# Transformer layer: normalised 16-head attention and block-quantised gated feed-forward

A Trainium2 kernel in raw Bass, and a series of changes to it. Each change is traced through the code, then its result is given.

The kernel runs 34 rounds. A full round projects queries, keys and values for the next head pair, computes scores, exponentials and value products for the current pair, and finishes the previous pair, with feed-forward steps set between. Every engine has its own instruction stream, and the tensor, scalar, vector and GPSIMD engines walk the same four units `k` of eight slots `s`; the `JOBS` table gives each small job a PSUM bank and its places on the tensor, scalar and vector engines. Bank `MB` is `mb`, while `X0` and `X1` are `sm_banks[2]` and `sm_banks[3]`, shared with the score maxima. Counting semaphores order the engines: for example `s_mx` counts maxima, `s_lo` low parts of keys and queries, `s_pv` value products and `s_x2` the additions of the "o" jobs to the residual `x2`.

## The inputs

The reference program's inputs, by name, type and shape:

~~~text
L0_attn_x: float32 [4, 1024, 128]
L0_attn_Wq: float32 [1024, 128]
L0_attn_Wk: float32 [1024, 128]
L0_attn_Wv: float32 [1024, 128]
L0_attn_Wo: float32 [128, 1024]
L0_attn_bo: float32 [128]
L0_ffn_w_gate: float32 [352, 128]
L0_ffn_w_up: float32 [352, 128]
L0_ffn_w_down: float32 [128, 352]
~~~

## The kernel

This version passes the check below. Parts that the changes do not touch are left out, as marked.

~~~python
import math
from contextlib import ExitStack
import concourse.bass as bass
from concourse import mybir
F32 = mybir.dt.float32
F32R = mybir.dt.float32r
BF16 = mybir.dt.bfloat16
F16 = mybir.dt.float16
U32 = mybir.dt.uint32
ALU = mybir.AluOpType
ACT = mybir.ActivationFunctionType
AX = mybir.AxisListType
P = 128
B, N, DIM = 4, 1024, 128
HEADS, DH = 16, 64
FF = 352
PAIRS = HEADS // 2
NPAIR = B * PAIRS
TILES = B * N // P
TB = N // P
HALF = N // 2
JT = N // P
IT = HALF // P
SLOTS = JT
QB = 16
FFC = [(0, 128), (128, 128), (256, 96)]
SCALE = float(DH) ** -0.5
LN_EPS = 1e-5
SM_EPS = 1e-10
LIFT = 64.0
MAX_UNIT = 1024.0
TINY = 2.0 ** -126
EPS_LIFTED = SM_EPS * math.exp(SCALE * LIFT)
VC = 1 + DH
MAGIC_HALF = 1.5 * 2.0 ** 22
EXPONENT = 0x7F800000
MB, X0, X1 = range(3)
JOBS = [("m", MB, (0, 0), (0, 1), (0, 0)), ("k0", X0, (0, 1), (0, 2), (0, 2)), ("k1", MB, (0, 2), (0, 3), (0, 3)),
        ("q0", MB, (0, 4), (0, 5), (0, 5)), ("q1", X0, (0, 5), (0, 6), (0, 6)),
        ("m", MB, (1, 0), (1, 1), (1, 0)), ("t0", X1, (1, 1), (1, 2), None), ("x", MB, (1, 3), (1, 4), None),
        ("o0", X0, (1, 5), None, (1, 6)), ("t1", X1, (1, 5), (1, 6), None), ("h0", MB, (1, 6), (1, 7), None),
        ("m", MB, (2, 0), (2, 1), (2, 0)), ("g0", X0, (2, 1), (2, 2), (2, 2)), ("h1", X1, (2, 1), (2, 2), None),
        ("w0", X1, (2, 1), (2, 2), None), ("w2", X1, (2, 1), (2, 2), None), ("u0", X1, (2, 2), None, (2, 3)),
        ("o1", MB, (2, 3), None, (2, 4)), ("d", X0, (2, 5), None, (2, 6)), ("n0", X0, (2, 5), (2, 6), (2, 6)),
        ("m", MB, (3, 0), (3, 1), (3, 0)), ("g1", X0, (3, 1), (3, 2), (3, 2)), ("w1", X1, (3, 1), (3, 2), None),
        ("n1", X1, (3, 1), (3, 2), (3, 2)), ("u1", X1, (3, 2), None, (3, 3)), ("v0", MB, (3, 3), (3, 4), (3, 4)),
        ("v1", X0, (3, 5), (3, 6), (3, 6))]
ON_PE, ON_ACT, ON_DVE = 2, 3, 4
AT_ROOT, AT_STATS, AT_NORM = (2, 3), (2, 2), (2, 5)
AT_X, AT_X_END = ((2, 7), (3, 2), (3, 3), (3, 6)), ((0, 2), (0, 6))
AT_H_BEGIN, AT_H = ((3, 6),), ((0, 2), (0, 3), (0, 6), (1, 2), (1, 3))
AT_LN_STATS, AT_LN_MEAN, AT_LN = ((1, 2), (1, 6)), (1, 7), ((1, 2), (1, 4), (2, 0), (2, 2))
AT_W = ((1, 2), (1, 2), (1, 4), (1, 6), (1, 6), (1, 6))
AT_W2 = ((2, 2), (2, 2), (2, 4), (2, 6), (2, 6), (2, 6))
W_QUANT = ((5, AT_W), (7, AT_W2), (8, AT_W))
AT_W_LIFT = {AT_W: (1, 5), AT_W2: (2, 5)}
AT_X_LIFT, AT_H_LIFT = (3, 5), (0, 5)
FIRST_FFN = PAIRS + 1
EARLY = (B - 1) * TB
TWOS = EARLY // 2
VALUES = {1: ((0, 0),), 2: ((0, 1),), 3: ((0, 2),), 4: ((1, 0),), 5: ((0, 3),), 6: ((1, 1),), 7: ((1, 2), (1, 3))}
W_TURNS = ((1, 0), (0, 0), (2, 0), (2, 1), (1, 1), (0, 1))
def wait(eng, sem, n):
    if isinstance(n, int) and n <= 0:
        return
    eng.wait_ge(sem, n)
def flags(r):
    return 2 <= r <= NPAIR + 1, 1 <= r <= NPAIR, r < NPAIR
def ffn_two(r, stage):
    at = r - FIRST_FFN - stage
    return at // 2 if at >= 0 and at % 2 == 0 and at // 2 < TWOS else None
# ... lines 72 to 95 left out
def job_ready(g, r, n):
    def of(r, last=len(JOBS)):
        return sum(1 for m in range(last) if JOBS[m][1] == JOBS[n][1] and runs(r, m))
    return sum(of(a) for a in range(r)) + of(r) * (g - r) + of(r, n + 1)
def has_max(r, k):
    prev, cur, nxt = flags(r)
    return cur if k < 2 else nxt
# ... lines 103 to 117 left out
def jobs_at(engine, r, k, s):
    return [n for n, job in enumerate(JOBS) if job[engine] == (k, s) and runs(r, n)]
def build(nc, x, wq, wk, wv, wo, bo, w_gate, w_up, w_down, out):
    with ExitStack() as ctx:
        def sb(name, shape, dt=F32):
            return ctx.enter_context(nc.sbuf_tensor(name, shape, dt))
        def psum(name, shape):
            return ctx.enter_context(nc.psum_tensor(name, shape, F32))
        def sem(name):
            return ctx.enter_context(nc.semaphore(name))
# ... lines 128 to 155 left out
        w_inv = sb("w_inv", [P, 3, PAIRS])
        wT = [sb(f"wT_{part}", [P, 3, PAIRS, P], F16) for part in ("high", "low")]
        wo_s = sb("wo_s", [P, PAIRS, DIM])
        v = [sb(f"v{n}", [P, JT, 2, 2 + 2 * DH], F16) for n in range(2)]
        probs = [sb(f"probs{n}", [P, JT, HALF]) for n in range(2)]
        p_low = [sb(f"p_low{n}", [P, JT, HALF], F16) for n in range(2)]
        w_raw = probs[0][:, 0:6, :].rearrange("p a (b d) -> p (a b) d", d=DIM).rearrange("p (m a) d -> p m a d", m=3)
        negm = [sb(f"negm{n}", [P, IT]) for n in range(2)]
        m_high = [sb(f"m_high{n}", [IT, P], F16) for n in range(2)]
        m_low = [sb(f"m_low{n}", [IT, P], F16) for n in range(2)]
        den = sb("den", [P, 2, IT])
        rden = sb("rden", [P, 2, IT])
        o_raw = [sb(f"o_raw{n}", [P, IT, VC]) for n in range(2)]
        o_n = [sb(f"o_n{n}", [P, TB, 2 * DH]) for n in range(2)]
        oT = sb("oT", [P, N])
        st_pair = psum("st", [P, 2, HALF])
        st = [st_pair[:, n, :] for n in range(2)]
        sm = psum("sm", [P, 4, 512])
        sm_banks = [sm[:, n, :] for n in range(4)]
        ob = psum("ob", [P, 512])
        mb = [psum("mb", [P, 512]), sm_banks[2], sm_banks[3]]
        s_x = [sem(f"x_loaded{b}") for b in range(B)]
        s_c = sem("consts_loaded")
        s_id = sem("ident_made")
        s_hf = sem("ln_consts_made")
# ... lines 181 to 228 left out
        def output_of(g, q, k):
            pq, pk = (q, k - 2) if k >= 2 else (1 - q, k + 2)
            return 4 * (g - 1) + k - 2, pq, pk // 2, (pk % 2) * IT
# ... lines 232 to 254 left out
        def rounds(eng, body):
            def alone(r):
                body(r, r, (r + 1) % 2)
            for r in range(NPAIR + 2):
                alone(r)
        @block.sync
        def _(sp):
# ... lines 262 to 269 left out
            def round_(g, r, q):
                prev, cur, nxt = flags(r)
                def place_max(k):
                    head, half = (k + 1) // 2 % 2, (k + 1) % 2
                    n, u = 2 * (q if k < 3 else 1 - q) + head, (k + 1) % 2
                    wait(sp, s_mr, 4 * (g - 1) + k + 2)
                    for part, rows in enumerate((m_high, m_low)):
                        sp.dma_start(q_hm[n][part:part + 1, half * HALF:(half + 1) * HALF]
                                     .rearrange("a (t i) -> a t i", t=IT), rows[u][:, :]).then_inc(s_md[u], 16)
                if r == 0:
                    sp.wait_ge(s_qz, 4)
                if cur:
                    place_max(0)
                if nxt:
                    n = 2 * (1 - q)
                    wait(sp, s_hi, 4 * g + 2)
                    for h in range(2):
                        high = k_parts[0][h * DH:(h + 1) * DH, :]
                        sp.dma_start(k_hh[n + h][0:DH, :], high).then_inc(s_dkh[h], 16)
                        sp.dma_start(k_hh[n + h][DH:P, :], high).then_inc(s_dkh[h], 16)
                    wait(sp, s_lo, 4 * g + 2)
                    for h in range(2):
                        sp.dma_start(k_l1[n + h][DH:P, :], k_parts[1][h * DH:(h + 1) * DH, :]).then_inc(s_dkl[h], 16)
                if cur:
                    place_max(1)
                if nxt:
                    wait(sp, s_hi, 4 * g + 4)
                    for h in range(2):
                        high = q_parts[0][h * DH:(h + 1) * DH, :]
                        sp.dma_start(q_hl[n + h][0:DH, :], high).then_inc(s_dqh[h], 16)
                        if r:
                            sp.dma_start(q_hm[n + h][DH:P, :], high).then_inc(s_dqh[h], 16)
                    wait(sp, s_lo, 4 * g + 4)
                    for h in range(2):
                        sp.dma_start(q_hl[n + h][DH:P, :], q_parts[1][h * DH:(h + 1) * DH, :]).then_inc(s_dql[h], 16)
                if cur:
                    place_max(2)
                if ffn_two(r, 2) is not None:
                    ffn.store(sp, out_t, s_out, x2, ffn_two(r, 2))
                if nxt:
                    place_max(3)
# ... lines 311 to 313 left out
        def _(pool):
# ... lines 315 to 321 left out
            for n in range(4):
                pool.memset(k_l1[n][0:DH, :].bitcast(F32), 0.0).then_inc(s_kz, 1)
            for n in range(4):
                pool.memset(q_hm[n][0:DH, :].bitcast(F32), 0.0).then_inc(s_qz, 1)
            ffn.constants(pool)
            pool.wait_ge(s_hf, 3)
            def root(b):
                pool.wait_ge(s_dl, 3 * b + 3)
                pool.tensor_tensor(var_eps[:, :], mv[:, :, 1], eps[:, :], ALU.add).then_inc(s_rs, 1)
                pool.wait_ge(s_rs, 4 * b + 1)
                pool.tensor_tensor(rstd[:, :], var_eps[:, :], half[:, :], ALU.pow).then_inc(s_rs, 1)
# ... lines 333 to 335 left out
            def bias(b):
                pool.wait_ge(s_xn, 4 * (b + 1))
                pool.tensor_tensor(x2[:, b, :, :], x2[:, b, :, :],
                                   bo_b[:, :].unsqueeze(1).to_broadcast([P, TB, DIM]), ALU.add).then_inc(s_bo, 1)
            root(0)
            def scale_w(m, a, b):
                return pool.tensor_tensor(w_raw[:, m, a:b, :], w_raw[:, m, a:b, :],
                                          w_inv[:, m, a:b].unsqueeze(2).to_broadcast([P, b - a, DIM]), ALU.mult)
# ... lines 344 to 356 left out
            def round_(g, r, q):
                prev, cur, nxt = flags(r)
                for k in range(4):
                    for s in range(SLOTS):
                        if cur:
                            wait(pool, s_ex, 32 * (g - 1) + 8 * k + s + 1)
                            low_part(k % 2, s).then_inc(s_lp, 1)
                        if ffn_two(r, 0) is not None and (k, s) == AT_ROOT:
                            ffn.root(pool, ffn_two(r, 0))
                        if 1 <= r < 2 * B - 1 and r % 2 and (k, s) == AT_ROOT:
                            root((r + 1) // 2)
                        if 3 <= r < 2 * B and r % 2 and (k, s) == (3, SLOTS - 1):
                            bias(r // 2)
            def low_part(b, j):
                p = probs[b][:, j, :]
                return pool.tensor_tensor(p_low[b][:, j, :], p, p.bitcast(BF16)[:, 1::2], ALU.subtract)
# ... lines 373 to 375 left out
        def _(pe):
            pe.wait_ge(s_id, 2)
            def turn_x(bank, b, c):
                pe.wait_ge(s_xn, 4 * b + 2 * c + 2)
                for t in range(4):
                    last = pe.transpose(bank[:, t * P:(t + 1) * P], xn[:, 4 * c + t, :], ident[:, :])
                return last
            def turn_w(m, h, bank):
                for a in range(4):
                    last = pe.transpose(bank[:, a * P:(a + 1) * P], w_raw[:, m, 4 * h + a, :], ident[:, :])
                last.then_inc(s_wt, 1)
            pe.wait_ge(s_ks, 1)
            pe.transpose(sm_banks[0][0:PAIRS, 0:P], qk_scale[:, :], ident[:, :]).then_inc(s_kt, 1)
            turn_x(mb[X0], 0, 0).then_inc(s_xt, 1)
            pe.wait_ge(s_kh, 1)
            turn_w(1, 0, st[0])
            turn_x(mb[MB], 0, 1).then_inc(s_xt, 1)
            pe.wait_ge(s_ks, 4)
            pe.matmul(sm_banks[0][:, P:P + 2 * PAIRS], ones_8[:, :], head_diag[:, :, :].rearrange("c h a -> c (h a)"),
                      start=True, stop=True).then_inc(s_kt, 1)
            pe.wait_ge(s_ws[0], 1)
            turn_w(0, 0, st[1])
            def turn_rest():
                pe.wait_ge(s_we, 2)
                pe.wait_ge(s_ws[2], 1)
                turn_w(2, 0, st[0])
                turn_w(2, 1, st[1])
                pe.wait_ge(s_ws[1], 1)
                turn_w(1, 1, ob)
                pe.wait_ge(s_mr, 1)
                turn_w(0, 1, mb[MB])
            def of_pair(w, m, g):
                return w[:, m, bass.ds(g % PAIRS, 1), :].rearrange("p a n -> p (a n)")
            def of_batch(x, g, at, n):
                return x[:, bass.ds(g // PAIRS, 1), at:at + n].rearrange("p a n -> p (a n)")
            def job(name, g, r, q, n):
                bank = mb[JOBS[n][1]]
                c = int(name[1:] or 0)
                before = job_before(r, n)
                maxima = maxima_ahead(r, *JOBS[n][ON_PE]) if JOBS[n][1] != MB else None
                if maxima is not None and (before is None or maxima[1] > (r - before[1], *JOBS[before[0]][ON_PE])):
                    wait(pe, s_mx, maxima[0] + 1)
# ... lines 418 to 445 left out
                elif name[0] == "w":
                    last = ffn.turn_weights(pe, bank, c, ident)
                elif name[0] in "xguhd":
                    last = ffn.job(pe, name[0], c, bank, ffn_two(r, 2 if name[0] in "hd" else 1), ident)
                else:
                    unit = JOBS[n][ON_PE][0]
                    wait(pe, s_mx, 4 * (4 * (g - 1) + unit + 2))
                    last = pe.transpose(bank[0:IT, 0:P], negm[(unit + 1) % 2][:, :], ident[:, :])
                last.then_inc(mb_ready[JOBS[n][1]], 1)
            def round_(g, r, q):
                prev, cur, nxt = flags(r)
                if r == 1:
                    pe.wait_ge(s_init, 4)
                    pe.wait_ge(s_k1, 4)
                    pe.wait_ge(s_ws[3], 1)
                for k in range(4):
                    head, half = k // 2, k % 2
                    unit = 4 * (g - 1) + k
                    def scores(d):
                        n = 2 * q + 1 if k < 2 else 2 * (1 - q)
                        h = n % 2
                        if k % 2 == 0 and d == 0:
                            wait(pe, s_dkh[h], 32 * (g + (1 if k else 0)))
                            wait(pe, s_dqh[h], 32 * (g + (1 if k else 0)))
                        earlier = maxima_ahead(r, k, 4 * d - 1)
# ... lines 471 to 473 left out
                                wait(pe, *taken(last[0], g - last[1]))
                        for a in range(2):
                            pair = 4 * (unit + 2) + 2 * d + a
                            wait(pe, s_mx, pair - 1)
                            t = half * IT + 2 * d + a
                            for h, q_rows in enumerate((q_hl[n], q_hm[n])):
                                rows = slice(h * DH, (h + 1) * DH)
                                last = pe.matmul(sm_banks[2 * (1 - a) + h], q_rows[rows, t * P:(t + 1) * P],
                                                 k_hh[n][rows, h * 512:(h + 1) * 512], start=True, stop=True)
                            last.then_inc(s_sm, 2)
                    for s in range(SLOTS):
                        slot = 8 * k + s
                        if has_max(r, k) and s % 4 == 0:
                            scores(s // 4)
                        if cur:
                            n = 2 * q + head
                            if s == 0:
                                wait(pe, s_md[k % 2], 32 * (2 * (g - 1) + k // 2 + 1))
                                if half == 0:
                                    wait(pe, s_dkl[head], 16 * g)
                                    wait(pe, s_dql[head], 16 * g)
                            wait(pe, s_ex, 32 * (g - 1) + slot - 1)
                            pe.matmul(st[s % 2][:, :], k_hh[n][:, s * P:(s + 1) * P],
                                      q_hl[n][:, half * HALF:(half + 1) * HALF], start=True, stop=False)
                            pe.matmul(st[s % 2][:, :], k_l1[n][:, s * P:(s + 1) * P],
                                      q_hm[n][:, half * HALF:(half + 1) * HALF], start=False, stop=True
                                      ).then_inc(s_st, 1)
                        if prev if k == 0 else cur:
                            pq, ph = (1 - q, 1) if k == 0 else (q, (k - 1) // 2)
                            for low, t in VALUES.get(s, ()):
                                if (low, t) == (0, 0):
                                    wait(pe, s_ob, unit - 1)
                                    wait(pe, s_ex, 8 * unit)
                                    if k == 1:
                                        wait(pe, s_v, 2 * g)
                                if (low, t) == (1, 0):
                                    wait(pe, s_lp, JT * unit)
                                o = t * VC
                                for j in range(JT):
                                    v_j = v[pq][:, j, ph, :]
# ... lines 514 to 536 left out
        def _(act):
            def high_x(b, c, bank):
                nc.scalar.activation(xT[0][:, b, c * HALF:(c + 1) * HALF], bank[:, :], ACT.Copy).then_inc(s_xh, 1)
            def high_w(n):
                m, h = W_TURNS[n]
                act.wait_ge(s_wt, n + 1)
                nc.scalar.activation(wT[0][:, m, 4 * h:4 * h + 4, :].rearrange("p a n -> p (a n)"), w_banks[n][:, :],
                                     ACT.Copy).then_inc(s_wh, 1)
            act.wait_ge(s_vs, 5)
            for a in range(PAIRS):
# ... lines 547 to 554 left out
            def take(name, g, r, q, m):
# ... lines 556 to 558 left out
                if name[0] == "q":
                    wait(act, mb_ready[JOBS[m][1]], ready)
                    for h in range(2 * (1 - c)):
                        wait(act, s_dqh[h], 32 * g)
                    nc.scalar.activation(q_parts[0][:, cols], bank[:, :], ACT.Copy).then_inc(s_hi, 1)
                elif name[0] == "k":
                    if g == 0:
# ... lines 566 to 571 left out
                elif name[0] == "t":
                    wait(act, mb_ready[JOBS[m][1]], ready)
                    nc.scalar.activation(oT[:, cols], bank[:, :], ACT.Copy).then_inc(s_ot, 1)
                elif name[0] == "v":
                    wait(act, mb_ready[JOBS[m][1]], ready)
                    nc.scalar.activation(v[1 - q][:, 4 * c:4 * c + 4, :, 2:2 + DH],
                                         bank[:, :].rearrange("p (t h d) -> p t h d", t=4, h=2), ACT.Copy).then_inc(s_vh, 1)
                elif name[0] == "n":
                    wait(act, mb_ready[JOBS[m][1]], ready)
# ... lines 581 to 587 left out
                elif name[0] == "m":
                    wait(act, mb_ready[JOBS[m][1]], ready)
                    nc.scalar.activation(m_high[(JOBS[m][ON_PE][0] + 1) % 2][:, :], bank[0:IT, 0:P],
                                         ACT.Copy, scale=1.0 / MAX_UNIT).then_inc(s_mh, 1)
            def normed(b, c):
                act.wait_ge(s_rs, 4 * b + 4)
                if c == 0:
                    wait(act, s_xe, 2 * b)
                for t in range(2 * c, 2 * c + 2):
                    last = nc.scalar.activation(xn[:, t, :], x2[:, b, t, :], ACT.Identity, bias=nmr[:, t:t + 1],
                                                scale=rstd[:, t:t + 1])
                last.then_inc(s_xn, 1)
            def out_taken(g, q, k):
                at = output_of(g, q, k)[0]
                wait(act, s_pv, at + 1)
                nc.scalar.activation(o_raw[k % 2][:, :, :].rearrange("p t n -> p (t n)"), ob[:, 0:IT * VC], ACT.Copy
                                     ).then_inc(s_ob, 1)
            def round_(g, r, q):
                prev, cur, nxt = flags(r)
                for k in range(4):
                    unit = 4 * (g - 1) + k
                    for s in range(SLOTS):
                        if s == 0 and (prev if k < 2 else cur):
                            out_taken(g, q, k)
                        if 2 <= r <= 2 * (B - 1) and r % 2 == 0 and (k, s) in AT_LN:
                            normed(r // 2, AT_LN.index((k, s)))
                        ffn.beside_scalar(act, r, (k, s))
                        if ffn_two(r, 0) is not None and (k, s) == AT_NORM:
                            ffn.normed(act, x2, ffn_two(r, 0))
                        for n in jobs_at(ON_ACT, r, k, s):
                            take(JOBS[n][0], g, r, q, n)
                        if r == 0 and (k, s) == (1, 3):
                            wait(act, s_hi, 4)
                            for h in range(2):
                                act.dma_start(q_hm[h][DH:P, :], q_parts[0][h * DH:(h + 1) * DH, :]).then_inc(s_dqh[h], 16)
                        if r == 0 and (k, s) == (3, 3):
                            for n in range(2, 6):
                                high_w(n)
                        if cur:
                            wait(act, s_st, 32 * (g - 1) + 8 * k + s + 1)
                            if s == 0:
                                wait(act, s_pv, unit - 1)
                            pair, head = (g - 1) % PAIRS, k // 2
                            nc.scalar.activation(probs[k % 2][:, s, :], st[s % 2][:, :], ACT.Exp, bias=lift[:, 0:1],
                                                 scale=exp_scale[:, head, pair:pair + 1]).then_inc(s_ex, 1)
                        if s in (3, 4) and (prev if k < 2 else cur):
                            scaled(g, q, k, 2 * (s - 3))
            def scaled(g, q, k, first):
                at, pq, head, tile = output_of(g, q, k)
                wait(act, s_nr, at + 1)
                for t in range(first, first + 2):
                    last = nc.scalar.activation(o_n[pq][:, tile + t, head * DH:(head + 1) * DH], o_raw[k % 2][:, t, 1:VC],
                                                ACT.Copy, scale=rden[:, k % 2, t:t + 1])
                last.then_inc(s_on, 1)
            rounds(act, round_)
            ffn.scalar(act)
        @block.vector
        def _(dve):
            def ln_stats(b, c):
                if c == 0:
                    dve.wait_ge(s_x[b], 16)
                    wait(dve, s_dl, 3 * b)
                for t in range(4 * c, 4 * c + 4):
                    last = nc.vector.bn_stats(stats[:, t, :], x2[:, b, t, :])
                last.then_inc(s_dl, 1)
            def ln_mean(b):
                dve.wait_ge(s_dl, 3 * b + 2)
                wait(dve, s_xn, 4 * b)
                for t in range(TB):
                    last = nc.vector.bn_aggr(mv[:, t, :], stats[:, t, :])
                last.then_inc(s_dl, 1)
# ... lines 659 to 662 left out
                    last = nc.vector.tensor_scalar(xn[:, t, :], x2[:, b, t, :], mv[:, t, 0:1], rstd[:, t:t + 1],
                                                   ALU.subtract, ALU.mult)
                last.then_inc(s_xn, 1)
            def low_x(b, c, bank):
                high = xT[0][:, b, c * HALF:(c + 1) * HALF]
                dve.wait_ge(s_xh, 2 * b + c + 1)
                nc.vector.tensor_tensor(xT[1][:, b, c * HALF:(c + 1) * HALF], bank[:, :], high, ALU.subtract
                                        ).then_inc(s_xe, 1)
            nc.vector.memset(lift[:, :], SCALE * LIFT).then_inc(s_init, 1)
            nc.vector.memset(ones_8[:, :], 1.0).then_inc(s_init, 1)
            for n in range(2):
                nc.vector.memset(v[n][:, :, :, 1:2], 1.0).then_inc(s_init, 1)
            ln_stats(0, 0)
            ln_stats(0, 1)
            ln_mean(0)
            def top(m):
                dve.wait_ge(s_wl[m], 16)
                nc.vector.tensor_reduce(w_inv[:, m, :], w_raw[:, m, :, :], AX.X, ALU.max, apply_absolute_value=True
                                        ).then_inc(s_vs, 1)
            def scales(a, b, at):
                dve.wait_ge(s_vs, at)
                nc.vector.tensor_scalar(w_inv[:, a:b, :], w_inv[:, a:b, :], 2.0 ** -100, None, ALU.max).then_inc(s_vs, 1)
                dve.wait_ge(s_vs, at + 1)
                nc.vector.tensor_scalar(w_scale[:, a:b, :].bitcast(U32), w_inv[:, a:b, :].bitcast(U32), EXPONENT, None,
                                        ALU.bitwise_and).then_inc(s_vs, 1)
# ... lines 688 to 695 left out
            def head_tops():
                dve.wait_ge(s_kt, 1)
                nc.vector.tensor_reduce(head_top[:, :], sm_banks[0][0:PAIRS, 0:P].rearrange("a (h d) -> a h d", h=2),
                                        AX.X, ALU.max).then_inc(s_ks, 1)
                dve.wait_ge(s_ks, 2)
                nc.vector.tensor_scalar(head_top[:, :], head_top[:, :], TINY, None, ALU.max).then_inc(s_ks, 1)
# ... lines 702 to 713 left out
            def low_w(n):
                m, h = W_TURNS[n]
                dve.wait_ge(s_wh, n + 1)
                nc.vector.tensor_tensor(wT[1][:, m, 4 * h:4 * h + 4, :].rearrange("p a n -> p (a n)"), w_banks[n][:, :],
                                        wT[0][:, m, 4 * h:4 * h + 4, :].rearrange("p a n -> p (a n)"), ALU.subtract
                                        ).then_inc(s_we, 1)
# ... lines 720 to 728 left out
            def take(name, g, r, q, m):
                bank, c = mb[JOBS[m][1]], int(name[1:] or 0)
                cols = slice(c * HALF, (c + 1) * HALF)
                if name[0] == "q":
# ... lines 733 to 735 left out
                    nc.vector.tensor_tensor(q_parts[1][:, cols], bank[:, :], q_parts[0][:, cols], ALU.subtract
                                            ).then_inc(s_lo, 1)
                elif name[0] == "k":
                    wait(dve, s_hi, 4 * g + c + 1)
                    for h in range(2 * (1 - c)):
                        wait(dve, s_dkl[h], 16 * g)
                    nc.vector.scalar_tensor_tensor(out=k_parts[1][:, cols], in0=bank[:, :],
                                                   scalar=k_scale[:, g % PAIRS:g % PAIRS + 1], in1=k_parts[0][:, cols],
                                                   op0=ALU.mult, op1=ALU.subtract).then_inc(s_lo, 1)
                elif name[0] == "m":
                    u, number = (JOBS[m][ON_PE][0] + 1) % 2, 4 * (g - 1) + JOBS[m][ON_PE][0] + 2
                    wait(dve, s_mh, number)
                    nc.vector.scalar_tensor_tensor(out=m_low[u][:, :], in0=bank[0:IT, 0:P], scalar=1.0 / MAX_UNIT,
                                                   in1=m_high[u][:, :], op0=ALU.mult, op1=ALU.subtract).then_inc(s_mr, 1)
                elif name[0] == "v":
                    part = v[1 - q][:, 4 * c:4 * c + 4, :, :]
                    wait(dve, s_vh, 2 * g + c + 1)
                    nc.vector.tensor_tensor(part[:, :, :, 2 + DH:2 + 2 * DH], bank[:, :].rearrange("p (t h d) -> p t h d", t=4, h=2),
                                            part[:, :, :, 2:2 + DH], ALU.subtract).then_inc(s_v, 1)
                elif name[0] == "n":
                    low_x(r // 2, c, bank)
                elif name[0] in "gud":
                    wait(dve, mb_ready[JOBS[m][1]], job_ready(g, r, m))
                    ffn.take_vector(dve, name[0], c, bank, x2, ffn_two(r, 2 if name == "d" else 1))
                elif name[0] == "o":
                    dst = x2[:, bass.ds((g - 2) // PAIRS, 1), 4 * c:4 * c + 4, :].rearrange("p a t d -> p (a t d)")
                    wait(dve, mb_ready[JOBS[m][1]], job_ready(g, r, m))
                    if r <= 2 or r == FIRST_FFN:
                        dve.wait_ge(s_bo, 1 if r <= 2 else B)
                    wait(dve, s_x2, 2 * (g - 2) + c)
                    nc.vector.tensor_tensor(dst, dst, bank[:, :], ALU.add).then_inc(s_x2, 1)
            def reciprocals(g, q, k):
                at = output_of(g, q, k)[0]
                wait(dve, s_ob, at + 1)
                nc.vector.tensor_scalar(den[:, k % 2, :], o_raw[k % 2][:, :, 0], EPS_LIFTED, None, ALU.add).then_inc(s_dn, 1)
                wait(dve, s_dn, at + 1)
                nc.vector.reciprocal(rden[:, k % 2, :], den[:, k % 2, :]).then_inc(s_nr, 1)
            def round_(g, r, q):
                prev, cur, nxt = flags(r)
                for k in range(4):
                    unit = 4 * (g - 1) + k
                    for s in range(SLOTS):
                        if has_max(r, k) and s % 4 < 2:
                            pair = 4 * (unit + 2) + 2 * (s // 4) + s % 4
                            wait(dve, s_sm, 2 * (pair + 1))
                            banks = sm[:, 2 * (1 - s % 4):2 * (1 - s % 4) + 2, :]
                            nc.vector.tensor_reduce(negm[k % 2][:, pair % 4:pair % 4 + 1], banks.rearrange("p a n -> p (a n)"),
                                                    AX.X, ALU.max, negate=True).then_inc(s_mx, 1)
                        if s == 0 and (prev if k < 2 else cur):
                            reciprocals(g, q, k)
                        for n in jobs_at(ON_DVE, r, k, s):
                            take(JOBS[n][0], g, r, q, n)
                        if r == 0 and (k, s) == (3, 3):
                            for n in range(2, 6):
                                low_w(n)
                        if 1 <= r < 2 * B - 1 and r % 2:
                            if (k, s) in AT_LN_STATS:
                                ln_stats((r + 1) // 2, AT_LN_STATS.index((k, s)))
                            if (k, s) == AT_LN_MEAN:
                                ln_mean((r + 1) // 2)
                        for n, (at, places) in enumerate(W_QUANT):
                            for part, place in enumerate(places):
                                if r == at and (k, s) == place:
                                    ffn.quant_weights(dve, n, part)
                        ffn.beside_vector(dve, x2, r, (k, s))
                        if r == NPAIR + 1:
                            if (k, s) == (1, 7):
                                dve.wait_ge(s_x2, 2 * NPAIR - 1)
                                ffn.late_stats(dve, x2, 0)
                            if (k, s) == (2, 7):
                                dve.wait_ge(s_x2, 2 * NPAIR)
                                ffn.late_stats(dve, x2, 1)
                                dve.wait_ge(s_pv, 4 * NPAIR)
                                ffn.late_x(dve, x2, 0)
                            if (k, s) == (3, 1):
                                ffn.late_x(dve, x2, 1)
            rounds(dve, round_)
            ffn.vector(dve, x2)
ALL_BUT_LAST = -1
class Ffn:
    STEPS = 10
    LATE = (TILES - EARLY) // 2
    def __init__(self, nc, sb, sem, st, sm, ob, mb, probs, p_low, xn, ln_small, ln_consts):
        self.nc = nc
        self.gate, self.up, self.turn, self.down = st, sm, ob, mb
# ... lines 821 to 889 left out
    def constants(self, pool):
        pool.memset(self.wgu[:, :, :], 0.0).then_inc(self.s_wz, 1)
    def quant(self, dve, scratch, data, width, at, part=None):
# ... lines 893 to 896 left out
        def blocks(a):
            return a.rearrange("p (n k) -> p n k", k=QB)
        def spread(a):
            return a.unsqueeze(2).to_broadcast([P, nb, QB])
        if part in (ALL_BUT_LAST, 0):
            nc.vector.tensor_reduce(amax, blocks(data), AX.X, ALU.max, apply_absolute_value=True).then_inc(q, 1)
            dve.wait_ge(q, at + 1)
            nc.vector.tensor_scalar(scale, amax, 1.0 / 6.0, 1e-12, ALU.mult, ALU.max).then_inc(q, 1)
# ... lines 905 to 914 left out
        if part == ALL_BUT_LAST:
            dve.wait_ge(q, at + 6)
            nc.vector.tensor_scalar(w, w, 1.0, MAGIC_HALF, ALU.max, ALU.mult).then_inc(q, 1)
            dve.wait_ge(q, at + 7)
            nc.vector.tensor_tensor(v, v, w, ALU.add).then_inc(q, 1)
            dve.wait_ge(q, at + 8)
            nc.vector.tensor_tensor(v, w, v, ALU.subtract).then_inc(q, 1)
        if part == 3:
            dve.wait_ge(q, at + 7)
            nc.vector.scalar_tensor_tensor(out=v, in0=w, scalar=MAGIC_HALF, in1=v, op0=ALU.max, op1=ALU.add).then_inc(q, 1)
        if part == 4:
            dve.wait_ge(q, at + 8)
# ... lines 927 to 931 left out
    def lift_steps(self, act, width, at):
        w = self.small[4][:, 0:width]
        act.wait_ge(self.s_q, at + 6)
        self.nc.scalar.activation(w, w, ACT.Copy, scale=MAGIC_HALF).then_inc(self.s_q, 1)
    def beside_scalar(self, act, r, here):
        for n, (at, places) in enumerate(W_QUANT):
# ... lines 938 to 945 left out
    def quant_weights(self, dve, n, part):
        if n == 0 and part == 0:
            dve.wait_ge(self.s_wl, 16 * 5)
        if part == 0:
            wait(dve, self.s_q, self.STEPS * n)
        w = self.wd[:, :] if n == 2 else self.wgu[:, 3 * n:3 * n + 3, :].rearrange("p c d -> p (c d)")
        self.quant(dve, self.small, w, FF if n == 2 else 3 * DIM, self.STEPS * n, part)
# ... lines 953 to 968 left out
    def two(self, x2, n):
        return x2[:, :, :, :].rearrange("p b t d -> p (b t) d")[:, 2 * n:2 * n + 2, :]
    def steps(self, n, hidden):
        return self.STEPS * (3 + hidden) + 2 * self.STEPS * n
    def beside_vector(self, dve, x2, r, here):
        nc = self.nc
        n = ffn_two(r, 1)
        if n is not None:
            for part, place in enumerate(AT_X_END):
                if here == place:
                    self.quant(dve, self.small, self.xq[:, :], 2 * DIM, self.steps(n, False), part + 4)
            for part, place in enumerate(AT_H_BEGIN):
                if here == place:
                    if part == 0:
                        dve.wait_ge(self.s_hm, 2 * n + 2)
                    self.quant(dve, self.small, self.hq[:, :], 2 * FF, self.steps(n, True), part)
        n = ffn_two(r, 2)
        if n is not None:
            for part, place in enumerate(AT_H):
                if here == place:
                    self.quant(dve, self.small, self.hq[:, :], 2 * FF, self.steps(n, True), part + 1)
        n = ffn_two(r, 0)
        if n is not None:
            x = self.two(x2, n)
            if here == AT_STATS:
                for t in range(2):
                    last = nc.vector.bn_stats(self.st1[:, t, :], x[:, t, :])
                last.then_inc(self.s_st, 1)
                dve.wait_ge(self.s_st, 2 * n + 1)
                nc.vector.memset(self.spare[:, :], 0.0)
                for t in range(2):
                    last = nc.vector.bn_aggr(self.mv1[:, t, :], self.st1[:, t, :])
                last.then_inc(self.s_st, 1)
            for part, place in enumerate(AT_X):
                if here == place:
                    if part == 0:
                        dve.wait_ge(self.s_xn, n + 1)
                    self.quant(dve, self.small, self.xq[:, :], 2 * DIM, self.steps(n, False), part)
    def root(self, pool, n):
        pool.wait_ge(self.s_st, 2 * n + 2)
        pool.tensor_tensor(self.ve1[:, :], self.mv1[:, :, 1], self.eps[:, 0:2], ALU.add).then_inc(self.s_rt, 1)
        pool.wait_ge(self.s_rt, 4 * n + 1)
        pool.tensor_tensor(self.rs1[:, :], self.ve1[:, :], self.half[:, 0:2], ALU.pow).then_inc(self.s_rt, 1)
# ... lines 1012 to 1043 left out
    def take_scalar(self, name, t, bank):
        nc = self.nc
        if name == "x":
            nc.scalar.activation(self.xqT1[:, :], bank[:, 0:2 * P], ACT.Copy).then_inc(self.s_xqT, 1)
        elif name == "g":
            nc.scalar.activation(self.th[:, :], bank[:, 0:FF], ACT.Tanh, scale=0.5).then_inc(self.s_th, 1)
        else:
            m = FFC[2][1]
            nc.scalar.activation(self.hT1[:, t, 0:2, :].rearrange("p c n -> p (c n)"), bank[:, 0:2 * P], ACT.Copy)
            nc.scalar.activation(self.hT1[0:m, t, 2, :], bank[0:m, 2 * P:3 * P], ACT.Copy).then_inc(self.s_hT, 1)
    def take_vector(self, dve, name, t, bank, x2, n):
        nc = self.nc
        if name == "g":
            dve.wait_ge(self.s_th, 2 * n + t + 1)
            nc.vector.scalar_tensor_tensor(out=self.ha[:, :], in0=self.th[:, :], scalar=1.0, in1=bank[:, 0:FF],
                                           op0=ALU.add, op1=ALU.mult).then_inc(self.s_ha, 1)
        elif name == "u":
            dve.wait_ge(self.s_ha, 2 * n + t + 1)
# ... lines 1062 to 1066 left out
    def store(self, sp, out_t, s_out, x2, n):
        sp.wait_ge(self.s_fin, n + 1)
        sp.dma_start(out_t[:, 2 * n:2 * n + 2, :], self.two(x2, n)).then_inc(s_out, 16)
    def sync(self, sp, out_t, s_out, x2):
        for i in range(self.LATE):
            sp.wait_ge(self.s_lf, 2 * i + 2)
            sp.dma_start(out_t[:, EARLY + 2 * i:EARLY + 2 * i + 2, :], x2[:, B - 1, 2 * i:2 * i + 2, :]).then_inc(s_out, 16)
        sp.wait_ge(s_out, 16 * (TWOS + self.LATE))
    def late_q(self, j):
        return self.STEPS * (3 + 2 * TWOS) + (self.STEPS - 1) * j
    def late_data(self, j):
        if j < 2:
            return self.xn[:, 4 * j:4 * j + 4, :].rearrange("p t d -> p (t d)"), HALF
        return self.h[j % 2][:, :, :].rearrange("p t n -> p (t n)"), 2 * FF
# ... lines 1081 to 1096 left out
        def gate(i):
            for t in range(2):
                pool.wait_ge(self.s_si, 6 * i + 3 * t + 3)
                pool.tensor_tensor(self.ga[:, t, :], self.sg[:, t, :], self.g2[:, t, :], ALU.mult).then_inc(self.s_lg, 1)
# ... lines 1101 to 1111 left out
        def turn_x(c):
            pe.wait_ge(self.s_lq, c + 1)
            for t in range(4):
                last = pe.transpose(self.turn[c][:, t * P:(t + 1) * P], self.xn[:, 4 * c + t, :], ident[:, :])
            last.then_inc(self.s_xt, 1)
# ... lines 1117 to 1146 left out
        def copy_x(c):
            act.wait_ge(self.s_xt, c + 1)
            nc.scalar.activation(self.xqT[:, c * HALF:(c + 1) * HALF], self.turn[c][:, :], ACT.Copy).then_inc(self.s_xe, 1)
# ... lines 1150 to 1169 left out
    def late_stats(self, dve, x2, c):
        nc = self.nc
        tiles = range(4 * c, 4 * c + 4)
        for t in tiles:
            last = nc.vector.bn_stats(self.st8[:, t, :], x2[:, B - 1, t, :])
        last.then_inc(self.s_st, 1)
        dve.wait_ge(self.s_st, 2 * TWOS + 2 * c + 1)
        for t in tiles:
            last = nc.vector.bn_aggr(self.mv8[:, t, :], self.st8[:, t, :])
        last.then_inc(self.s_st, 1)
# ... lines 1180 to 1190 left out
        def add(i):
            for t in range(2):
                dve.wait_ge(self.s_dn, 2 * i + t + 1)
                dst = x2[:, B - 1, 2 * i + t, :]
                nc.vector.tensor_tensor(dst, dst, self.down[t][:, 0:DIM], ALU.add).then_inc(self.s_lf, 1)
# ... lines 1196 to 1210 left out
def kernel(L0_attn_x, L0_attn_Wq, L0_attn_Wk, L0_attn_Wv, L0_attn_Wo, L0_attn_bo, L0_ffn_w_gate, L0_ffn_w_up,
# ... lines 1212 to 1227 left out
    aps = [nc.dram_tensor(n, a.shape, mybir.dt.from_np(a.dtype), kind="ExternalInput").ap() for n, a in arrays.items()]
    out = nc.dram_tensor("out", (B, N, DIM), F32, kind="ExternalOutput").ap()
# ... lines 1230 to 1232 left out
~~~

## The check

Each version is built for the chip and then run in the instruction-level simulator with its race detector on. The run must end, and the outputs must be finite and agree with the reference within bounds. A version can fail by a data race (a PSUM bank conflict among them), a semaphore race, a deadlock, NaN or inf, wrong values, a read of memory that it has not written, or a refusal by the build. The simulator fills memory that was never written with NaN and refuses most reads of bytes that still belong to an earlier tile.

## Change 1, to the kernel above

~~~diff
--- before.py
+++ after.py
@@ -165,7 +165,7 @@
         m_low = [sb(f"m_low{n}", [IT, P], F16) for n in range(2)]
         den = sb("den", [P, 2, IT])
         rden = sb("rden", [P, 2, IT])
-        o_raw = [sb(f"o_raw{n}", [P, IT, VC]) for n in range(2)]
+        o_raw = [sb(f"o_raw{n}", [P, IT, 1 + VC]) for n in range(2)]
         o_n = [sb(f"o_n{n}", [P, TB, 2 * DH]) for n in range(2)]
         oT = sb("oT", [P, N])
         st_pair = psum("st", [P, 2, HALF])
@@ -600,8 +600,8 @@
             def out_taken(g, q, k):
                 at = output_of(g, q, k)[0]
                 wait(act, s_pv, at + 1)
-                nc.scalar.activation(o_raw[k % 2][:, :, :].rearrange("p t n -> p (t n)"), ob[:, 0:IT * VC], ACT.Copy
-                                     ).then_inc(s_ob, 1)
+                nc.scalar.activation(o_raw[k % 2][:, :, 1:1 + VC], ob[:, 0:IT * VC].rearrange("p (t n) -> p t n", n=VC),
+                                     ACT.Copy).then_inc(s_ob, 1)
             def round_(g, r, q):
                 prev, cur, nxt = flags(r)
                 for k in range(4):
@@ -636,7 +636,7 @@
                 at, pq, head, tile = output_of(g, q, k)
                 wait(act, s_nr, at + 1)
                 for t in range(first, first + 2):
-                    last = nc.scalar.activation(o_n[pq][:, tile + t, head * DH:(head + 1) * DH], o_raw[k % 2][:, t, 1:VC],
+                    last = nc.scalar.activation(o_n[pq][:, tile + t, head * DH:(head + 1) * DH], o_raw[k % 2][:, t, 2:1 + VC],
                                                 ACT.Copy, scale=rden[:, k % 2, t:t + 1])
                 last.then_inc(s_on, 1)
             rounds(act, round_)
@@ -672,6 +672,7 @@
             nc.vector.memset(ones_8[:, :], 1.0).then_inc(s_init, 1)
             for n in range(2):
                 nc.vector.memset(v[n][:, :, :, 1:2], 1.0).then_inc(s_init, 1)
+                nc.vector.memset(o_raw[n][:, :, 0:1], EPS_LIFTED).then_inc(s_init, 1)
             ln_stats(0, 0)
             ln_stats(0, 1)
             ln_mean(0)
@@ -767,7 +768,7 @@
             def reciprocals(g, q, k):
                 at = output_of(g, q, k)[0]
                 wait(dve, s_ob, at + 1)
-                nc.vector.tensor_scalar(den[:, k % 2, :], o_raw[k % 2][:, :, 0], EPS_LIFTED, None, ALU.add).then_inc(s_dn, 1)
+                nc.vector.tensor_reduce(den[:, k % 2, :], o_raw[k % 2][:, :, 0:2], AX.X, ALU.add).then_inc(s_dn, 1)
                 wait(dve, s_dn, at + 1)
                 nc.vector.reciprocal(rden[:, k % 2, :], den[:, k % 2, :]).then_inc(s_nr, 1)
             def round_(g, r, q):
~~~

The change gives each `o_raw` tile a leading column preset to `EPS_LIFTED`, shifts the data columns by one, and forms `den` with a `tensor_reduce`. Two things are to be checked: whether `pe.wait_ge(s_init, 4)` still orders both `v` ones-column memsets before the matmuls that read them, and whether the `o_raw` memsets are complete before `reciprocals` reads column 0.

The vector engine now increments `s_init` six times, for `lift`, `ones_8`, `v[0]`, `o_raw[0]`, `v[1]` and `o_raw[1]` in that order, so a count of 4 covers `v[0]` and not `v[1]`. In round 1 `q` is 0 and value matmuls run only for k of 1 and above, with `pq` equal to `q`, so they read `v[0]`. `v[1]` is first read in round 2 at k = 1, behind `wait(pe, s_v, 2 * g)`, which is 4. The fourth `s_v` increment is a vector subtraction of round 1, issued after the `v[1]` memset on a queue that the Trainium skill's PSUM page calls strict FIFO. Both ones columns are ordered.

`ln_mean(0)` follows the memsets and waits for `s_dl` at 2, which `ln_stats(0, 1)`, also issued after them, provides. Every `reciprocals` call lies beyond that wait, so column 0 is complete. `out_taken` writes only `1:1 + VC`, so `EPS_LIFTED` stays; the reduce adds columns 0 and 1, and `scaled` reads the 64 values at `2:1 + VC`.

Verdict: it passes the check.

Result: the version passed the check.

## Change 2, to the kernel above

This one passes the check and is taken as given; a later change starts from it.

~~~diff
--- before.py
+++ after.py
@@ -35,22 +35,23 @@
 MAGIC_HALF = 1.5 * 2.0 ** 22
 EXPONENT = 0x7F800000
 MB, X0, X1 = range(3)
-JOBS = [("m", MB, (0, 0), (0, 1), (0, 0)), ("k0", X0, (0, 1), (0, 2), (0, 2)), ("k1", MB, (0, 2), (0, 3), (0, 3)),
-        ("q0", MB, (0, 4), (0, 5), (0, 5)), ("q1", X0, (0, 5), (0, 6), (0, 6)),
-        ("m", MB, (1, 0), (1, 1), (1, 0)), ("t0", X1, (1, 1), (1, 2), None), ("x", MB, (1, 3), (1, 4), None),
-        ("o0", X0, (1, 5), None, (1, 6)), ("t1", X1, (1, 5), (1, 6), None), ("h0", MB, (1, 6), (1, 7), None),
-        ("m", MB, (2, 0), (2, 1), (2, 0)), ("g0", X0, (2, 1), (2, 2), (2, 2)), ("h1", X1, (2, 1), (2, 2), None),
-        ("w0", X1, (2, 1), (2, 2), None), ("w2", X1, (2, 1), (2, 2), None), ("u0", X1, (2, 2), None, (2, 3)),
-        ("o1", MB, (2, 3), None, (2, 4)), ("d", X0, (2, 5), None, (2, 6)), ("n0", X0, (2, 5), (2, 6), (2, 6)),
-        ("m", MB, (3, 0), (3, 1), (3, 0)), ("g1", X0, (3, 1), (3, 2), (3, 2)), ("w1", X1, (3, 1), (3, 2), None),
-        ("n1", X1, (3, 1), (3, 2), (3, 2)), ("u1", X1, (3, 2), None, (3, 3)), ("v0", MB, (3, 3), (3, 4), (3, 4)),
-        ("v1", X0, (3, 5), (3, 6), (3, 6))]
+JOBS = [("m", X1, (0, 1), (0, 2), (0, 2)), ("k0", X0, (0, 1), (0, 2), (0, 2)), ("k1", MB, (0, 2), (0, 3), (0, 3)),
+        ("q0", X0, (0, 5), (0, 6), (0, 6)), ("t0", X1, (0, 6), (0, 7), None),
+        ("m", X1, (1, 1), (1, 2), (1, 2)), ("o0", X0, (1, 1), None, (1, 2)), ("q1", MB, (1, 2), (1, 3), (1, 3)),
+        ("t1", X0, (1, 5), (1, 6), None), ("x", MB, (1, 5), (1, 6), None),
+        ("g0", MB, (1, 7), (2, 0), (2, 2)), ("h0", MB, (1, 7), (2, 0), None), ("w2", MB, (1, 7), (2, 0), None),
+        ("m", X1, (2, 1), (2, 2), (2, 2)), ("o1", X0, (2, 1), None, (2, 2)),
+        ("h1", MB, (2, 3), (2, 4), None), ("w0", MB, (2, 3), (2, 4), None),
+        ("u0", X1, (2, 5), None, (2, 6)), ("n0", X0, (2, 5), (2, 6), (2, 6)),
+        ("g1", MB, (2, 7), (3, 0), (3, 2)), ("d", MB, (2, 6), None, (2, 7)), ("w1", MB, (2, 7), (3, 0), None),
+        ("m", X1, (3, 1), (3, 2), (3, 2)), ("u1", X0, (3, 1), None, (3, 2)), ("v0", MB, (3, 3), (3, 4), (3, 4)),
+        ("v1", X0, (3, 5), (3, 6), (3, 6)), ("n1", X1, (3, 5), (3, 6), (3, 6))]
 ON_PE, ON_ACT, ON_DVE = 2, 3, 4
-AT_ROOT, AT_STATS, AT_NORM = (2, 3), (2, 2), (2, 5)
-AT_X, AT_X_END = ((2, 7), (3, 2), (3, 3), (3, 6)), ((0, 2), (0, 6))
-AT_H_BEGIN, AT_H = ((3, 6),), ((0, 2), (0, 3), (0, 6), (1, 2), (1, 3))
-AT_LN_STATS, AT_LN_MEAN, AT_LN = ((1, 2), (1, 6)), (1, 7), ((1, 2), (1, 4), (2, 0), (2, 2))
-AT_W = ((1, 2), (1, 2), (1, 4), (1, 6), (1, 6), (1, 6))
+AT_ROOT, AT_STATS, AT_NORM = (2, 0), (2, 0), (2, 3)
+AT_X, AT_X_END = ((2, 6), (3, 2), (3, 4), (3, 6)), ((0, 0), (1, 0))
+AT_H_BEGIN, AT_H = ((3, 6),), ((0, 0), (0, 4), (1, 0), (1, 4), (1, 6))
+AT_LN_STATS, AT_LN_MEAN, AT_LN = ((1, 0), (1, 4)), (1, 6), ((1, 2), (1, 4), (2, 0), (2, 2))
+AT_W = ((1, 0), (1, 0), (1, 4), (1, 6), (1, 6), (1, 6))
 AT_W2 = ((2, 2), (2, 2), (2, 4), (2, 6), (2, 6), (2, 6))
 W_QUANT = ((5, AT_W), (7, AT_W2), (8, AT_W))
 AT_W_LIFT = {AT_W: (1, 5), AT_W2: (2, 5)}
@@ -402,7 +403,7 @@
                 turn_w(2, 1, st[1])
                 pe.wait_ge(s_ws[1], 1)
                 turn_w(1, 1, ob)
-                pe.wait_ge(s_mr, 1)
+                wait(pe, s_lo, 4)
                 turn_w(0, 1, mb[MB])
             def of_pair(w, m, g):
                 return w[:, m, bass.ds(g % PAIRS, 1), :].rearrange("p a n -> p (a n)")
~~~

## Change 3, on top of change 1

~~~diff
--- before.py
+++ after.py
@@ -455,7 +455,7 @@
             def round_(g, r, q):
                 prev, cur, nxt = flags(r)
                 if r == 1:
-                    pe.wait_ge(s_init, 4)
+                    pe.wait_ge(s_init, 6)
                     pe.wait_ge(s_k1, 4)
                     pe.wait_ge(s_ws[3], 1)
                 for k in range(4):
~~~

The change raises the count of `s_init` that the tensor engine waits for at round 1 from 4 to 6. Two things are to be checked: whether six increments of `s_init` always arrive without depending on work behind this wait, and whether the memset of `o_raw` column 0 is ordered before the `tensor_reduce` in `reciprocals`.

Six memsets carry `.then_inc(s_init, 1)`: `lift`, `ones_8`, and one of `v[n]` and one of `o_raw[n]` for each of two `n`, so 2 + 2 * 2 = 6. They head the vector engine's instructions; only function definitions stand above them, and `dve.wait_ge(s_x[b], 16)` in `ln_stats(0, 0)` comes after. A memset has no input to wait for. All six increments arrive whatever the tensor engine is doing, and the awaited 6 equals the total, so the wait at `r == 1` ends and covers `v[1]` as well.

Column 0 of `o_raw` is written and read by the same engine. The Trainium skill's VectorE page says that program order alone does not make such a read safe. `ln_mean(0)` supplies the wait: it holds the vector engine until `s_dl` is 2, the increment of `ln_stats(0, 1)`, which follows both memsets on a FIFO queue. `reciprocals` is called only from `round_`, behind that point. `out_taken` writes `1:1 + VC`, so nothing overwrites the preset column between the memset and the `tensor_reduce`.

Verdict: it passes the check.

Result: the version passed the check.

## Change 4, to the kernel above

~~~diff
--- before.py
+++ after.py
@@ -402,7 +402,7 @@
                 turn_w(2, 1, st[1])
                 pe.wait_ge(s_ws[1], 1)
                 turn_w(1, 1, ob)
-                pe.wait_ge(s_mr, 1)
+                wait(pe, s_lo, 4)
                 turn_w(0, 1, mb[MB])
             def of_pair(w, m, g):
                 return w[:, m, bass.ds(g % PAIRS, 1), :].rearrange("p a n -> p (a n)")
@@ -802,7 +802,7 @@
                             if (k, s) == (1, 7):
                                 dve.wait_ge(s_x2, 2 * NPAIR - 1)
                                 ffn.late_stats(dve, x2, 0)
-                            if (k, s) == (2, 7):
+                            if (k, s) == (2, 5):
                                 dve.wait_ge(s_x2, 2 * NPAIR)
                                 ffn.late_stats(dve, x2, 1)
                                 dve.wait_ge(s_pv, 4 * NPAIR)
~~~

The change makes `turn_rest` wait for `s_lo` at 4 instead of `s_mr` at 1, and moves the second `late_stats` and first `late_x` from (2, 7) to (2, 5). Two things are to be checked: whether `s_x2` and `s_pv` can reach their awaited counts by (2, 5), and whether `s_lo` at 4 means every earlier reader of `mb[MB]` is finished before `turn_w(0, 1, mb[MB])`.

In round 33 the "o1" addition stands at (2, 4) on the vector queue; it waits for `s_x2` at 2 * 31 + 1 = 63 and brings it to 64, which is `2 * NPAIR`. `reciprocals` at (1, 0) has `at` = 127 and waits for `s_ob` at 128, which the scalar engine gives only after `s_pv` reaches 128. Both counts exist by (2, 5).

In round 0 the fourth `s_lo` comes from "q1" at (0, 6). The "m" job at (3, 0) also uses `MB`: the scalar engine reads `bank[0:IT, 0:P]` into `m_high` after `mb_ready` alone, and the vector engine reads it after `s_mh`. The kernel above waits for `s_mr` at 1, so the "m" transpose stands ahead of `turn_rest`. Its maxima were reduced after "q1" on the vector queue, so `s_lo` is already 4 and holds nothing back.

`turn_w(0, 1, mb[MB])` then writes all 512 columns on 128 partitions while the scalar engine may still read partitions 0-3. The Trainium skill's PSUM page requires a semaphore between two engines on one bank and quadrant; here none orders them.

Verdict: it fails with a data race.

Result: the version failed with a data race.

~~~text
PsumBankConflict: PSUM bank conflict (core 0): Activation READ(mb) and the earlier PE WRITE(mb) both use PSUM bank 7, partitions 0-31, and nothing orders them: the earlier instruction is PE instruction #59 and engine Activation is only synchronized with PE instructions through #43. Two engines may not access one 2048-byte PSUM bank within the same 32-partition quadrant at the same time, reads included and whether or not their bytes overlap (here partitions 0-127 on PE and 0-3 on Activation): the bank is one single-ported RAM per partition and the hardware does not arbitrate. On trn2 the NEFF runs to completion and NRT reports TRAINIUM_NC_ERROR_TYPE_PSUM_COLLISION (NRT_EXEC_COMPLETED_WITH_ERR, code 1004), a colliding read can return corrupted data and a colliding Activation or DVE write is mostly dropped; measured for every pairing of a PE write, an Activation read or write and a DVE read or write in one block, clean across quadrants and across banks. Order the two with a semaphore wait, or put them on different banks. (neuron-cc's scheduler fences such pairs, in a pass concourse does not run; Tile serializes the accesses to each PSUM bank.)
[cut]
~~~

## Change 5, on top of change 2

This one passes the check and is taken as given; later changes start from it.

~~~diff
--- before.py
+++ after.py
@@ -403,7 +403,7 @@
                 turn_w(2, 1, st[1])
                 pe.wait_ge(s_ws[1], 1)
                 turn_w(1, 1, ob)
-                wait(pe, s_lo, 4)
+                pe.wait_ge(s_mr, 1)
                 turn_w(0, 1, mb[MB])
             def of_pair(w, m, g):
                 return w[:, m, bass.ds(g % PAIRS, 1), :].rearrange("p a n -> p (a n)")
@@ -800,10 +800,10 @@
                                     ffn.quant_weights(dve, n, part)
                         ffn.beside_vector(dve, x2, r, (k, s))
                         if r == NPAIR + 1:
-                            if (k, s) == (1, 7):
+                            if (k, s) == (1, 5):
                                 dve.wait_ge(s_x2, 2 * NPAIR - 1)
                                 ffn.late_stats(dve, x2, 0)
-                            if (k, s) == (2, 7):
+                            if (k, s) == (2, 3):
                                 dve.wait_ge(s_x2, 2 * NPAIR)
                                 ffn.late_stats(dve, x2, 1)
                                 dve.wait_ge(s_pv, 4 * NPAIR)
~~~

## Change 6, on top of change 5

~~~diff
--- before.py
+++ after.py
@@ -403,7 +403,7 @@
                 turn_w(2, 1, st[1])
                 pe.wait_ge(s_ws[1], 1)
                 turn_w(1, 1, ob)
-                pe.wait_ge(s_mr, 1)
+                wait(pe, s_lo, 4)
                 turn_w(0, 1, mb[MB])
             def of_pair(w, m, g):
                 return w[:, m, bass.ds(g % PAIRS, 1), :].rearrange("p a n -> p (a n)")
~~~

The change makes `turn_rest` wait for `s_lo` to reach 4, instead of `s_mr` to reach 1, before `turn_w(0, 1, mb[MB])`. Two things are to be checked: whether the four `s_lo` increments need nothing that the tensor engine issues after this wait, and whether every earlier job in `mb[MB]` has been fully read by the scalar and vector engines at that count.

`s_lo` gets one increment from each of "k0", "k1", "q0" and "q1", which in round 0 stand on the vector engine at (0, 2), (0, 3), (0, 6) and (1, 3), with tensor places from (0, 1) to (1, 2). The version it starts from waits at this line for `s_mr` at 1, given by the "m" entry with tensor place (3, 1), where `number` is 1. That wait can end only if (3, 1) is ahead of `turn_rest`, so the four projections are ahead as well. Their subtractions also precede the "m" one on the vector queue, so the new count arrives first and depends on nothing behind the wait.

In this table "m" lies in `X1`. `ffn_two` gives None below round 9, feed-forward weights are quantised from round 5, and "v0" needs the third weight that `turn_rest` itself turns. The `MB` jobs ahead are therefore "k1" and "q1". Each vector subtraction reads the bank together with the high part that the scalar engine made from it. The fourth increment is that of "q1", issued after "k1" on a FIFO queue, so both engines have finished with `mb[MB]`.

Verdict: it passes the check.

Result: the version passed the check.
